# The last batch group of the dense tower: second layer computed batch-major, output dot product moved to the vector engine, with its small operands kept in the retired `mates` buffer

A Trainium2 kernel in raw Bass, reviewed for correctness before it was run.

## The reference

~~~python
import numpy as np
import jax
import jax.numpy as jnp
def _softmax(x, axis=-1):
    return jax.nn.softmax(x, axis=axis)
def _gelu(x):
    return jax.nn.gelu(x, approximate=True)
def _silu(x):
    return jax.nn.silu(x)
def _sigmoid(x):
    return jax.nn.sigmoid(x)
def _layernorm(x, axis=-1, eps=1e-05):
    m = jnp.mean(x, axis=axis, keepdims=True)
    v = jnp.var(x, axis=axis, keepdims=True)
    return (x - m) / jnp.sqrt(v + eps)
def _scatter_add(tgt, idx, src, axis=0):
    return tgt.at[idx].add(src)
def _segment_sum(src, seg, n):
    return jax.ops.segment_sum(src, seg, n)
kernel_name = 'mk_dlrm_tower_d1_rec_r8_2c91ea'
def setup_inputs(seed: int=0):
    np.random.seed(seed)
    _w = jnp.asarray
    def _rec_inputs():
        import jax
        import jax.numpy as jnp
        _tk = jax.random.key(seed)
        dense_ctx = jax.random.normal(jax.random.fold_in(_tk, 190), (1024, 16), jnp.float32)
        ids = jnp.stack([jax.random.randint(jax.random.fold_in(_tk, 200 + f), (1024,), 0, v, jnp.int32) for f, v in enumerate([1250, 125000, 1000, 125000, 1000, 12500, 1250, 1000, 1000, 125000, 1000, 1000, 1250, 125000, 1000, 12500, 125000, 1000, 1250, 125000, 12500, 1000, 1250, 12500, 12500, 125000, 1000, 1000, 1000, 1250, 12500, 12500])], axis=1)
        tbl_0 = 0.05 * jax.random.normal(jax.random.fold_in(_tk, 500 + 0), (1250, 16), jnp.float32)
        tbl_1 = 0.05 * jax.random.normal(jax.random.fold_in(_tk, 500 + 1), (125000, 16), jnp.float32)
        tbl_2 = 0.05 * jax.random.normal(jax.random.fold_in(_tk, 500 + 2), (1000, 16), jnp.float32)
        tbl_3 = 0.05 * jax.random.normal(jax.random.fold_in(_tk, 500 + 3), (125000, 16), jnp.float32)
        tbl_4 = 0.05 * jax.random.normal(jax.random.fold_in(_tk, 500 + 4), (1000, 16), jnp.float32)
        tbl_5 = 0.05 * jax.random.normal(jax.random.fold_in(_tk, 500 + 5), (12500, 16), jnp.float32)
        tbl_6 = 0.05 * jax.random.normal(jax.random.fold_in(_tk, 500 + 6), (1250, 16), jnp.float32)
        tbl_7 = 0.05 * jax.random.normal(jax.random.fold_in(_tk, 500 + 7), (1000, 16), jnp.float32)
        tbl_8 = 0.05 * jax.random.normal(jax.random.fold_in(_tk, 500 + 8), (1000, 16), jnp.float32)
        tbl_9 = 0.05 * jax.random.normal(jax.random.fold_in(_tk, 500 + 9), (125000, 16), jnp.float32)
        tbl_10 = 0.05 * jax.random.normal(jax.random.fold_in(_tk, 500 + 10), (1000, 16), jnp.float32)
        tbl_11 = 0.05 * jax.random.normal(jax.random.fold_in(_tk, 500 + 11), (1000, 16), jnp.float32)
        tbl_12 = 0.05 * jax.random.normal(jax.random.fold_in(_tk, 500 + 12), (1250, 16), jnp.float32)
        tbl_13 = 0.05 * jax.random.normal(jax.random.fold_in(_tk, 500 + 13), (125000, 16), jnp.float32)
        tbl_14 = 0.05 * jax.random.normal(jax.random.fold_in(_tk, 500 + 14), (1000, 16), jnp.float32)
        tbl_15 = 0.05 * jax.random.normal(jax.random.fold_in(_tk, 500 + 15), (12500, 16), jnp.float32)
        tbl_16 = 0.05 * jax.random.normal(jax.random.fold_in(_tk, 500 + 16), (125000, 16), jnp.float32)
        tbl_17 = 0.05 * jax.random.normal(jax.random.fold_in(_tk, 500 + 17), (1000, 16), jnp.float32)
        tbl_18 = 0.05 * jax.random.normal(jax.random.fold_in(_tk, 500 + 18), (1250, 16), jnp.float32)
        tbl_19 = 0.05 * jax.random.normal(jax.random.fold_in(_tk, 500 + 19), (125000, 16), jnp.float32)
        tbl_20 = 0.05 * jax.random.normal(jax.random.fold_in(_tk, 500 + 20), (12500, 16), jnp.float32)
        tbl_21 = 0.05 * jax.random.normal(jax.random.fold_in(_tk, 500 + 21), (1000, 16), jnp.float32)
        tbl_22 = 0.05 * jax.random.normal(jax.random.fold_in(_tk, 500 + 22), (1250, 16), jnp.float32)
        tbl_23 = 0.05 * jax.random.normal(jax.random.fold_in(_tk, 500 + 23), (12500, 16), jnp.float32)
        tbl_24 = 0.05 * jax.random.normal(jax.random.fold_in(_tk, 500 + 24), (12500, 16), jnp.float32)
        tbl_25 = 0.05 * jax.random.normal(jax.random.fold_in(_tk, 500 + 25), (125000, 16), jnp.float32)
        tbl_26 = 0.05 * jax.random.normal(jax.random.fold_in(_tk, 500 + 26), (1000, 16), jnp.float32)
        tbl_27 = 0.05 * jax.random.normal(jax.random.fold_in(_tk, 500 + 27), (1000, 16), jnp.float32)
        tbl_28 = 0.05 * jax.random.normal(jax.random.fold_in(_tk, 500 + 28), (1000, 16), jnp.float32)
        tbl_29 = 0.05 * jax.random.normal(jax.random.fold_in(_tk, 500 + 29), (1250, 16), jnp.float32)
        tbl_30 = 0.05 * jax.random.normal(jax.random.fold_in(_tk, 500 + 30), (12500, 16), jnp.float32)
        tbl_31 = 0.05 * jax.random.normal(jax.random.fold_in(_tk, 500 + 31), (12500, 16), jnp.float32)
        _rk = jax.random.fold_in(_tk, 7)
        W_top1 = 0.0693375 * jax.random.normal(jax.random.fold_in(_tk, 801), (208, 512), jnp.float32)
        W_top2 = 0.0441942 * jax.random.normal(jax.random.fold_in(_tk, 802), (512, 256), jnp.float32)
        W_top3 = 0.0625 * jax.random.normal(jax.random.fold_in(_tk, 803), (256, 1), jnp.float32)
        b_top1 = jnp.zeros((512,), jnp.float32)
        b_top2 = jnp.zeros((256,), jnp.float32)
        return (dense_ctx, ids, tbl_0, tbl_1, tbl_2, tbl_3, tbl_4, tbl_5, tbl_6, tbl_7, tbl_8, tbl_9, tbl_10, tbl_11, tbl_12, tbl_13, tbl_14, tbl_15, tbl_16, tbl_17, tbl_18, tbl_19, tbl_20, tbl_21, tbl_22, tbl_23, tbl_24, tbl_25, tbl_26, tbl_27, tbl_28, tbl_29, tbl_30, tbl_31, W_top1, b_top1, W_top2, b_top2, W_top3)
    dense_ctx, ids, tbl_0, tbl_1, tbl_2, tbl_3, tbl_4, tbl_5, tbl_6, tbl_7, tbl_8, tbl_9, tbl_10, tbl_11, tbl_12, tbl_13, tbl_14, tbl_15, tbl_16, tbl_17, tbl_18, tbl_19, tbl_20, tbl_21, tbl_22, tbl_23, tbl_24, tbl_25, tbl_26, tbl_27, tbl_28, tbl_29, tbl_30, tbl_31, W_top1, b_top1, W_top2, b_top2, W_top3 = _rec_inputs()
    def _L0_rec_setup():
        import jax, jax.numpy as jnp
        import numpy as np
        B, M, D = (2048, 32, 16)
        LAYERS = [64, 64, 64]
        key = jax.random.key(seed)
        ks = jax.random.split(key, 4)
        inp = {'embeddings': jax.random.normal(ks[0], (B, M, D), dtype=jnp.float32)}
        hk_1 = M
        for i, hk in enumerate(LAYERS):
            scale = (2.0 / (M * hk_1 + hk)) ** 0.5
            inp[f'W{i}'] = jax.random.normal(ks[i + 1], (M, hk_1, hk), dtype=jnp.float32) * scale
            hk_1 = hk
        return inp
    _L0_rec_all = _L0_rec_setup()
    _L0_rec_in = {k: v for k, v in _L0_rec_all.items() if k in ('W0', 'W1', 'W2')}
    del _L0_rec_all
    return {'dense_ctx': dense_ctx, 'ids': ids, 'tbl_0': tbl_0, 'tbl_1': tbl_1, 'tbl_2': tbl_2, 'tbl_3': tbl_3, 'tbl_4': tbl_4, 'tbl_5': tbl_5, 'tbl_6': tbl_6, 'tbl_7': tbl_7, 'tbl_8': tbl_8, 'tbl_9': tbl_9, 'tbl_10': tbl_10, 'tbl_11': tbl_11, 'tbl_12': tbl_12, 'tbl_13': tbl_13, 'tbl_14': tbl_14, 'tbl_15': tbl_15, 'tbl_16': tbl_16, 'tbl_17': tbl_17, 'tbl_18': tbl_18, 'tbl_19': tbl_19, 'tbl_20': tbl_20, 'tbl_21': tbl_21, 'tbl_22': tbl_22, 'tbl_23': tbl_23, 'tbl_24': tbl_24, 'tbl_25': tbl_25, 'tbl_26': tbl_26, 'tbl_27': tbl_27, 'tbl_28': tbl_28, 'tbl_29': tbl_29, 'tbl_30': tbl_30, 'tbl_31': tbl_31, 'W_top1': W_top1, 'b_top1': b_top1, 'W_top2': W_top2, 'b_top2': b_top2, 'W_top3': W_top3, 'L0_rec_W0': _L0_rec_in['W0'], 'L0_rec_W1': _L0_rec_in['W1'], 'L0_rec_W2': _L0_rec_in['W2']}
def reference(dense_ctx, ids, tbl_0, tbl_1, tbl_2, tbl_3, tbl_4, tbl_5, tbl_6, tbl_7, tbl_8, tbl_9, tbl_10, tbl_11, tbl_12, tbl_13, tbl_14, tbl_15, tbl_16, tbl_17, tbl_18, tbl_19, tbl_20, tbl_21, tbl_22, tbl_23, tbl_24, tbl_25, tbl_26, tbl_27, tbl_28, tbl_29, tbl_30, tbl_31, W_top1, b_top1, W_top2, b_top2, W_top3, L0_rec_W0, L0_rec_W1, L0_rec_W2):
    import jax
    import jax.numpy as jnp
    def _L0_rec_ref(embeddings, W0, W1, W2):
        import jax, jax.numpy as jnp
        import numpy as np
        B, M, D = (2048, 32, 16)
        LAYERS = [64, 64, 64]
        x0 = embeddings
        xk = x0
        outs = []
        for W in (W0, W1, W2):
            xk = jax.nn.relu(jnp.einsum('bmd,bhd,mhk->bkd', x0, xk, W))
            outs.append(jnp.sum(xk, axis=2))
        return jnp.concatenate(outs, axis=1)
    e = jnp.stack([tbl_0[ids[:, 0]], tbl_1[ids[:, 1]], tbl_2[ids[:, 2]], tbl_3[ids[:, 3]], tbl_4[ids[:, 4]], tbl_5[ids[:, 5]], tbl_6[ids[:, 6]], tbl_7[ids[:, 7]], tbl_8[ids[:, 8]], tbl_9[ids[:, 9]], tbl_10[ids[:, 10]], tbl_11[ids[:, 11]], tbl_12[ids[:, 12]], tbl_13[ids[:, 13]], tbl_14[ids[:, 14]], tbl_15[ids[:, 15]], tbl_16[ids[:, 16]], tbl_17[ids[:, 17]], tbl_18[ids[:, 18]], tbl_19[ids[:, 19]], tbl_20[ids[:, 20]], tbl_21[ids[:, 21]], tbl_22[ids[:, 22]], tbl_23[ids[:, 23]], tbl_24[ids[:, 24]], tbl_25[ids[:, 25]], tbl_26[ids[:, 26]], tbl_27[ids[:, 27]], tbl_28[ids[:, 28]], tbl_29[ids[:, 29]], tbl_30[ids[:, 30]], tbl_31[ids[:, 31]]], axis=1)
    z = _L0_rec_ref(e, L0_rec_W0, L0_rec_W1, L0_rec_W2)
    z = z.reshape(z.shape[0], -1)
    h = jnp.concatenate([z, dense_ctx], axis=1)
    h = jnp.maximum(h @ W_top1 + b_top1, 0.0)
    h = jnp.maximum(h @ W_top2 + b_top2, 0.0)
    y = h @ W_top3
    return y
_drawn_inputs = setup_inputs
def setup_inputs(seed=0):
    import zlib
    import numpy as np
    out = dict(_drawn_inputs(seed))
    spreads = {'b_top1': (0.0, 2.0), 'b_top2': (0.0, 0.8)}
    factors = {'tbl_0': 8.0,
     'tbl_1': 8.0,
     'tbl_2': 8.0,
     'tbl_3': 8.0,
     'tbl_4': 8.0,
     'tbl_5': 8.0,
     'tbl_6': 8.0,
     'tbl_7': 8.0,
     'tbl_8': 8.0,
     'tbl_9': 8.0,
     'tbl_10': 8.0,
     'tbl_11': 8.0,
     'tbl_12': 8.0,
     'tbl_13': 8.0,
     'tbl_14': 8.0,
     'tbl_15': 8.0,
     'tbl_16': 8.0,
     'tbl_17': 8.0,
     'tbl_18': 8.0,
     'tbl_19': 8.0,
     'tbl_20': 8.0,
     'tbl_21': 8.0,
     'tbl_22': 8.0,
     'tbl_23': 8.0,
     'tbl_24': 8.0,
     'tbl_25': 8.0,
     'tbl_26': 8.0,
     'tbl_27': 8.0,
     'tbl_28': 8.0,
     'tbl_29': 8.0,
     'tbl_30': 8.0,
     'tbl_31': 8.0,
     'L0_rec_W0': 3.688,
     'L0_rec_W1': 8.0,
     'L0_rec_W2': 8.0,
     'dense_ctx': 7.483}
    for name, (base, spread) in spreads.items():
        noise = np.random.default_rng([zlib.crc32(name.encode()), seed]).standard_normal(out[name].shape)
        drawn = base * np.exp(spread * noise) if base else spread * noise
        out[name] = jnp.asarray(drawn.astype(out[name].dtype))
    for name, factor in factors.items():
        out[name] = (out[name] * factor).astype(out[name].dtype)
    return out
~~~

## The kernel before

This version passed the check below.

~~~python
import concourse.bass as bass
from concourse import mybir
from contextlib import ExitStack
COPIES = "CCCCDABDABDABDABCDABCDABCDABCD"
LIST_PARTS = ((0, 16, 0, 5, 3, 4), (0, 16, 1, 16, 4, 4), (0, 16, 0, 18, 4, 3), (0, 8, 1, 0, 1, 4), (8, 8, 1, 4, 3, 4))
LAYER0_TILES = (0, 1, 2, 3, 4)
MATES = 104
def field_of(copy):
    return 8 * "ABCD".index(COPIES[copy // 8]) + copy % 8
def cin_tower_kernel(nc, dense_t, ids, table, first_row, w_top1, b_top1, w_top2, b_top2, w_top3,
                     w0_in, w0_swapped_in, w1_in, w2_in, y_out):
    fp32, i32 = mybir.dt.float32, mybir.dt.int32
    ALU, ACT = mybir.AluOpType, mybir.ActivationFunctionType
    P = 128
    _, PERIODS, GATHERS = ids.shape
    FIELDS = len(first_row)
    EMB = table.shape[1]
    HID = w1_in.shape[2]
    CTX, BATCH = dense_t.shape
    TOP1, TOP2 = w_top1.shape[1], w_top2.shape[1]
    BT = BATCH // PERIODS
    HALF = 512
    PART = HALF // 2
    N = 2 * HALF
    DH = EMB // 2
    QUAD = P // FIELDS
    EMBS = 2
    TILES = FIELDS // QUAD
    STEPS = 2 * TILES
    UNITS = 2
    QUADS = TILES // UNITS
    SUBS = 2 * PERIODS
    L0 = len(LAYER0_TILES)
    RING0 = 5
    GROUPS = [(0, 4), (4, 4)]
    FIRST = [(0, 2), (2, 2), (4, 1), (5, 3)]
    BUFFERS = 3
    LISTS = 3
    RING = 5
    YV = 96
    LENGTH = 8 * len(COPIES)
    LAST = PERIODS - 1
    def streams(j):
        if j == 0:
            return [(1, 0), (1, 1)]
        if j == SUBS - 1:
            return [(2, j - 1), (2, j)]
        return [(1, j + 1), (2, j - 1)]
    def slot_of(layer, s):
        return max(s - 1, 0) if layer == 1 else min(s + 1, SUBS - 1)
    def vector_units(j):
        a, b = streams(j)
        if 1 <= j < SUBS - 1:
            a, b = b, a
        if j == 1:
            return [(*stream, half, u) for half in range(2) for stream in (a, b) for u in range(UNITS)]
        if j == SUBS - 1:
            return [(*stream, half, u) for stream in (a, b) for half in range(2) for u in range(UNITS)]
        return [(*stream, half, u) for half in range(2) for u in range(UNITS) for stream in (a, b)]
    MADE = [unit for j in range(SUBS) for unit in vector_units(j)]
    def made(layer, s, half, u):
        return MADE.index((layer, s, half, u)) + 1
    def pairs_of(j, half, u):
        return 2 * UNITS * j + UNITS * half + u + 1
    def taken(layer, s, half, u):
        j = slot_of(layer, s)
        return pairs_of(j, half, u) if j < SUBS - 1 else made(layer, s, half, u) - pairs_of(j, 0, 0) + 1
    FIELDS_AT = {(0, 3): 2}
    SUM0 = {}
    for q in range(3, PERIODS):
        FIELDS_AT[2 * q - 5, 3] = q
    for q in range(2, PERIODS):
        SUM0[2 * q - 2, 0] = [(k, q) for k in range(3)]
        SUM0[2 * q - 2, 1] = [(k, q) for k in range(3, L0)]
    def stretches(q):
        if q < 2:
            return [(0, GATHERS, 0)]
        if q == 2:
            return [(0, 9, 0), (9, 4, pairs_of(0, 0, 0)), (13, 3, pairs_of(0, 0, 1))]
        if q == 3:
            return [(0, 5, pairs_of(0, 1, 0)), (5, 5, pairs_of(0, 1, 1)), (10, 6, 0)]
        return [(0, 5, 0), (5, 5, pairs_of(2 * q - 6, 0, 1)), (10, 6, 0)]
    TOWER = [(0, 4), (4, 4), (8, 4), (12, 2), (14, 2)]
    TOWER_AT = {(11, 1): (0, 0), (13, 1): (0, 1), (15, 1): (0, 2), (17, 1): (0, 3),
                (19, 1): (1, 0), (21, 1): (1, 1), (23, 1): (1, 2), (25, 1): (1, 3),
                (27, 1): (2, 0), (29, 0): (2, 1), (29, 2): (2, 2), (30, 0): (2, 3),
                (30, 1): (3, 0), (31, 1): (3, 1), (31, 3): (3, 2)}
    def top1_stages(g):
        return 2 if TOWER[g][1] == 4 else 1
    def stages(g):
        return top1_stages(g) + 2
    def stages_before(g):
        return sum(stages(a) for a in range(g))
    def on_vector(q):
        return q < 2
    def made_before(q, k, vector):
        return sum(on_vector(a) == vector for a in range(q + 1) for b in range(L0) if (a, b) < (q, k))
    def slot(q, t):
        return q % BUFFERS * TILES + t
    def wait_for(eng, sem, value):
        if value > 0:
            eng.wait_ge(sem, value)
    with ExitStack() as ctx:
        def sb(name, shape, dt=fp32):
            return ctx.enter_context(nc.sbuf_tensor(name, shape, dt))
        def ps(name, shape):
            return ctx.enter_context(nc.psum_tensor(name, shape, fp32))
        def sem(name):
            return ctx.enter_context(nc.semaphore(name))
        w0 = sb("w0", [P, L0, HID])
        w1 = sb("w1", [P, STEPS, HID])
        w2 = sb("w2", [P, STEPS, HID])
        t1a = sb("t1a", [P, TOP1])
        t1b = sb("t1b", [HID + CTX, TOP1])
        t2 = sb("t2", [P, TOP1 // P, TOP2])
        t3 = sb("t3", [P, TOP2 // P])
        b1 = sb("b1", [P, TOP1 // P])
        b2 = sb("b2", [P, TOP2 // P])
        ident = sb("ident", [P, P])
        idx = sb("idx", [P, PERIODS, GATHERS], i32)
        emb = [sb(f"emb{n}", [P, GATHERS * EMB]) for n in range(EMBS)]
        rows = sb("rows", [P, BUFFERS * TILES, N])
        mates = sb("mates", [P, N])
        prod0 = sb("prod0", [P, RING0, N])
        prod = sb("prod", [P, RING, QUADS, HALF])
        base = prod0[:, 0, 0:GATHERS].bitcast(i32)
        zin12 = [sb(f"zin12{n}", [P, N]) for n in range(2)]
        zin3_field = sb("zin3_field", [HID + FIELDS, N])
        zin3, field = zin3_field[0:HID, :], zin3_field[HID:HID + FIELDS, :]
        za = sb("za", [P, BATCH])
        zb_yv = sb("zb_yv", [P, BATCH])
        zb, yv = zb_yv[0:HID + CTX, :], zb_yv[YV:YV + 1, :]
        h1 = sb("h1", [P, TOP1 // P, 4 * BT])
        h2 = sb("h2", [P, TOP2 // P, 4 * BT])
        w0_swapped = h1[:, :, :].rearrange("p m b -> p (m b)")[:, 0:L0 * HID].rearrange("p (t k) -> p t k", k=HID)
        x1 = [ps(f"x1{n}", [P, HALF]) for n in "ab"]
        x2 = [ps(f"x2{n}", [P, HALF]) for n in "ab"]
        acc = [ps(f"acc{n}", [P, HALF]) for n in "ab"]
        acc0 = ps("acc0", [P, HALF])
        spread = ps("spread", [P, HALF])
        tower = spread
        field_dram = nc.dram_tensor("field_dram", [LISTS, LENGTH, N], fp32, kind="Internal").ap()
        s_w0, s_w0sum, s_w12 = sem("s_w0"), sem("s_w0sum"), sem("s_w12")
        s_top, s_ctx = sem("s_top"), sem("s_ctx")
        s_idx, s_base, s_at = sem("s_idx"), sem("s_base"), sem("s_at")
        s_ident0, s_ident = sem("s_ident0"), sem("s_ident")
        s_gather = [sem(f"s_gather{n}") for n in range(EMBS)]
        s_turned, s_field, s_listed = sem("s_turned"), sem("s_field"), sem("s_listed")
        s_mates = sem("s_mates")
        s_rows = [sem(f"s_rows{g}") for g in range(len(GROUPS))]
        s_first = [sem(f"s_first{t}") for t in range(len(FIRST))]
        s_prod0v, s_prod0p = sem("s_prod0v"), sem("s_prod0p")
        s_prod, s_used = sem("s_prod"), sem("s_used")
        s_l0 = sem("s_l0")
        s_x1 = [sem(f"s_x1{n}") for n in "ab"]
        s_x2 = [sem(f"s_x2{n}") for n in "ab"]
        s_z1, s_z2, s_z3 = sem("s_z1"), sem("s_z2"), sem("s_z3")
        s_half12, s_half3 = sem("s_half12"), sem("s_half3")
        s_za, s_zb = sem("s_za"), sem("s_zb")
        s_tower, s_act, s_y = sem("s_tower"), sem("s_act"), sem("s_y")
        def tower_cols(g):
            first, count = TOWER[g]
            return slice(first * BT, (first + count) * BT)
        def sums_alone(s):
            return acc0 if s % 2 else acc[1]
        def last_group(g):
            return g == len(TOWER) - 1
        def top1_sums(g, j):
            width = TOWER[g][1] * BT
            return (spread, acc[0], *x2)[j][:, 0:width] if last_group(g) else tower[:, j * width:(j + 1) * width]
        def x_of(layer, s):
            return x2 if (layer, s) == (1, 1) else x1 if layer == 1 or s == SUBS - 1 else x2
        block = ctx.enter_context(nc.Block())
        @block.sync
        def _(sp):
            def list_fields(q):
                sp.wait_ge(s_field, q + 1)
                if q >= LISTS:
                    sp.wait_ge(s_prod, made(1, 2 * (q - LISTS), 0, UNITS - 1))
                for j, count, half, first, step, times in LIST_PARTS:
                    to = bass.AP(field_dram.tensor, (q % LISTS * LENGTH + first * 8) * N,
                                 [[HALF, 2 * count], [step * 8 * N, times], [1, HALF]])
                    part = bass.AP(zin3_field[:, :].tensor, (HID + 2 * j) * N + half * HALF,
                                   [[N, 2 * count], [0, times], [1, HALF]])
                    sp.dma_start(to, part).then_inc(s_listed, 16)
                sp.wait_ge(s_listed, (q + 1) * len(LIST_PARTS) * 16)
            def mates_in(q):
                wait_for(sp, s_prod0v, made_before(q, 0, True))
                wait_for(sp, s_prod0p, made_before(q, 0, False))
                part = bass.AP(field_dram.tensor, (q % LISTS * LENGTH + MATES) * N, [[N, P], [1, N]])
                sp.dma_start(mates[:, :], part).then_inc(s_mates, 16)
            def spread_rows(q, t, count, done):
                part = bass.AP(field_dram.tensor, (q % LISTS * LENGTH + t) * N, [[N, P], [1, count * N]])
                to = slot(q, t)
                sp.dma_start(rows[:, to:to + count, :], part).then_inc(done, 16)
            def rows_in(q, g):
                t, count = GROUPS[g]
                if q >= BUFFERS:
                    sp.wait_ge(s_prod, made(2, 2 * (q - BUFFERS) + 1, 1, g))
                wait_for(sp, s_rows[g], (q - 1) * 16)
                spread_rows(q, t, count, s_rows[g])
            sp.dma_start(idx[:, :, :], ids).then_inc(s_idx, 16)
            sp.dma_start(w0[:, :, :], w0_in).then_inc(s_w0, 16)
            sp.dma_start(w0_swapped, w0_swapped_in).then_inc(s_w0, 16)
            for w, w_in in ((w1, w1_in), (w2, w2_in)):
                sp.dma_start(w[:, :, :], w_in).then_inc(s_w12, 16)
            sp.dma_start(t1a[:, :], w_top1[0:P, :]).then_inc(s_top, 16)
            sp.dma_start(t1b[:, :], w_top1[P:, :]).then_inc(s_top, 16)
            sp.dma_start(t2[:, :, :], w_top2.rearrange("(t p) n -> p t n", p=P)).then_inc(s_top, 16)
            sp.dma_start(t3[:, :], w_top3.rearrange("(t p) o -> p (t o)", p=P),
                         allow_slow_non_contiguous=True).then_inc(s_top, 16)
            sp.dma_start(b1[:, :], b_top1.rearrange("(t p) -> p t", p=P),
                         allow_slow_non_contiguous=True).then_inc(s_top, 16)
            sp.dma_start(b2[:, :], b_top2.rearrange("(t p) -> p t", p=P),
                         allow_slow_non_contiguous=True).then_inc(s_top, 16)
            sp.dma_start(zb[HID:HID + CTX, :], dense_t).then_inc(s_ctx, 16)
            list_fields(0)
            mates_in(0)
            for g, (t, count) in enumerate(FIRST):
                spread_rows(0, t, count, s_first[g])
            for q in range(1, PERIODS):
                list_fields(q)
                mates_in(q)
                for g in range(len(GROUPS)):
                    rows_in(q, g)
            for g in range(len(TOWER)):
                sp.wait_ge(s_act, stages_before(g + 1))
                sp.dma_start(y_out[tower_cols(g), :].rearrange("b o -> o b"), yv[:, tower_cols(g)]).then_inc(s_y, 16)
            sp.wait_ge(s_y, len(TOWER) * 16)
        @block.gpsimd
        def _(pool):
            nc.gpsimd.memset(ident[:, :], 0.0).then_inc(s_ident0, 1)
            pool.wait_ge(s_ident0, 1)
            nc.gpsimd.affine_select(out=ident[:, :], in_=ident[:, :], compare_op=ALU.not_equal, fill=1.0,
                                    base=0, pattern=[[-1, P]], channel_multiplier=1).then_inc(s_ident, 1)
            def gather(q, halved=None):
                if q < PERIODS:
                    wait_for(pool, s_turned, q - EMBS + 1)
                for n, (first, count, pairs) in enumerate(stretches(q)):
                    if n == 2 and halved is not None:
                        halve(halved)
                    if q < PERIODS:
                        wait_for(pool, s_used, pairs)
                        for j in range(first, first + count):
                            pool.indirect_dma_start(
                                out=emb[q % EMBS][:, j * EMB:(j + 1) * EMB], out_offset=None, in_=table,
                                in_offset=bass.IndirectOffsetOnAxis(ap=idx[:, q, j:j + 1], axis=0)
                            ).then_inc(s_gather[q % EMBS], 16)
            def product0(q, k):
                t = LAYER0_TILES[k]
                if k == 0:
                    pool.wait_ge(s_mates, (q + 1) * 16)
                for g, (start, _) in enumerate(GROUPS):
                    if t == start:
                        pool.wait_ge(s_rows[g], q * 16)
                wait_for(pool, s_l0, q * L0 + k - RING0 + 1)
                nc.gpsimd.tensor_tensor(prod0[:, (q * L0 + k) % RING0, :], rows[:, slot(q, t), :], mates[:, :],
                                        ALU.mult).then_inc(s_prod0p, 1)
            def add_halves(z, done):
                by_d = z.rearrange("k (b d) -> k b d", d=EMB)
                nc.gpsimd.tensor_tensor(by_d[:, :, 0:DH], by_d[:, :, 0:DH], by_d[:, :, DH:EMB], ALU.add).then_inc(done, 1)
            def halve(q):
                p = q - 2
                pool.wait_ge(s_z1, p + 1)
                pool.wait_ge(s_z2, 2 * p + 2)
                add_halves(zin12[p % 2][:, :], s_half12)
                if p >= 1:
                    pool.wait_ge(s_z3, 2 * p)
                    add_halves(zin3, s_half3)
            pool.wait_ge(s_at, 1)
            gather(0)
            pool.wait_ge(s_turned, 1)
            gather(1)
            pool.wait_ge(s_l0, L0)
            gather(2)
            for q in range(2, PERIODS):
                gather(q + 1, q)
                for k in range(L0):
                    product0(q, k)
            halve(PERIODS)
            halve(PERIODS + 1)
        @block.vector
        def _(dve):
            for f, row in enumerate(first_row):
                part = slice(f // GATHERS * BT, (f // GATHERS + 1) * BT)
                last = nc.vector.memset(base[part, f % GATHERS:f % GATHERS + 1], row)
            last.then_inc(s_base, 1)
            dve.wait_ge(s_base, 1)
            dve.wait_ge(s_idx, 16)
            base_row = base.rearrange("q (o j) -> q o j", o=1).to_broadcast([P, PERIODS, GATHERS])
            nc.vector.tensor_tensor(idx[:, :, :], idx[:, :, :], base_row, ALU.add).then_inc(s_at, 1)
            dve.wait_ge(s_w0, 32)
            nc.vector.tensor_tensor(w0[:, :, :], w0[:, :, :], w0_swapped, ALU.add).then_inc(s_w0sum, 1)
            def rows_wait(q, t):
                if q == 0:
                    for g, (start, _) in enumerate(FIRST):
                        if t == start:
                            dve.wait_ge(s_first[g], 16)
                else:
                    for g, (start, _) in enumerate(GROUPS):
                        if t == start:
                            dve.wait_ge(s_rows[g], q * 16)
            def product0(q, k):
                t = LAYER0_TILES[k]
                if k == 0:
                    dve.wait_ge(s_mates, (q + 1) * 16)
                rows_wait(q, t)
                wait_for(dve, s_l0, q * L0 + k - RING0 + 1)
                nc.vector.tensor_tensor(prod0[:, (q * L0 + k) % RING0, :], rows[:, slot(q, t), :], mates[:, :],
                                        ALU.mult).then_inc(s_prod0v, 1)
            def outer(layer, s, half, u):
                n = made(layer, s, half, u) - 1
                q, c = s // 2, s % 2
                if (layer, half, c) == (1, 0, 0):
                    for t in range(QUADS * u, QUADS * (u + 1)):
                        rows_wait(q, t)
                if u == 0:
                    dve.wait_ge((s_x1 if layer == 1 else s_x2)[half], s + 1)
                if n >= RING:
                    dve.wait_ge(s_used, taken(*MADE[n - RING]))
                at = slot(q, QUADS * u)
                xs = x_of(layer, s)[half][:, :].rearrange("q (o n) -> q o n", o=1).to_broadcast([P, QUADS, HALF])
                nc.vector.tensor_tensor(prod[:, n % RING, :, :], rows[:, at:at + QUADS, c * HALF:(c + 1) * HALF], xs,
                                        ALU.mult).then_inc(s_prod, 1)
            def sum_d(to, z, count, done):
                nc.vector.tensor_reduce(to, z[:, :].rearrange("k (b d) -> k b d", d=EMB)[:, :, 0:count],
                                        mybir.AxisListType.X, ALU.add).then_inc(done, 1)
            def sum12(p):
                dve.wait_ge(s_half12, p + 1)
                sum_d(za[:, p * BT:(p + 1) * BT], zin12[p % 2], DH, s_za)
            def sum3(p):
                if p < LAST:
                    dve.wait_ge(s_half3, p + 1)
                else:
                    dve.wait_ge(s_z3, 2 * p + 2)
                sum_d(zb[0:HID, p * BT:(p + 1) * BT], zin3, DH if p < LAST else EMB, s_zb)
            for k in range(L0):
                product0(0, k)
            for j in range(SUBS):
                for i, unit in enumerate(vector_units(j)):
                    outer(*unit)
                    if j % 2 == 1:
                        if i == 5:
                            sum12(j // 2)
                        if i == 6 and j > 1:
                            sum3(j // 2 - 1)
                if j == 0:
                    for k in range(L0):
                        product0(1, k)
            sum3(LAST)
        @block.tensor
        def _(pe):
            def turn_fields(q, towers):
                wait_for(pe, s_field, q)
                wait_for(pe, s_act, towers)
                pe.wait_ge(s_gather[q % EMBS], (q // EMBS + 1) * GATHERS * 16)
                by_d = emb[q % EMBS][:, :].rearrange("b (n d) -> b d n", d=DH)
                for d in range(DH):
                    part = slice(d % QUAD * FIELDS, (d % QUAD + 1) * FIELDS)
                    mm = nc.tensor.matmul(spread[part, d // QUAD * P:(d // QUAD + 1) * P], by_d[:, d, :], ident[:, :],
                                          start=True, stop=True)
                mm.then_inc(s_turned, 1)
            def contract(to, w, operand, first, last):
                for c in range(2):
                    mm = nc.tensor.matmul(to[c * HID:(c + 1) * HID, :], w, operand[:, c * HALF:(c + 1) * HALF],
                                          start=first, stop=last)
                return mm
            def layer0(k, q):
                if on_vector(q):
                    pe.wait_ge(s_prod0v, made_before(q, k, True) + 1)
                else:
                    pe.wait_ge(s_prod0p, made_before(q, k, False) + 1)
                if k == 0:
                    wait_for(pe, s_x1[1], 2 * q)
                    wait_for(pe, s_z1, q)
                contract(acc0, w0[:, k, :], prod0[:, (q * L0 + k) % RING0, :], k == 0, k == L0 - 1).then_inc(s_l0, 1)
            def outer(j, half, u):
                units = [(*stream, half, u) for stream in streams(j)]
                pe.wait_ge(s_prod, max(made(*unit) for unit in units))
                if (half, u) == (0, 0) and j >= 2:
                    pe.wait_ge(s_x2[1], j)
                for i in range(QUADS):
                    step = half * TILES + QUADS * u + i
                    for side, (layer, s, _, _) in enumerate(units):
                        mm = nc.tensor.matmul(acc[j % 2][side * HID:(side + 1) * HID, :],
                                              (w1 if layer == 1 else w2)[:, step, :],
                                              prod[:, (made(layer, s, half, u) - 1) % RING, i, :],
                                              start=(step == 0), stop=(step == STEPS - 1))
                mm.then_inc(s_used, 1)
            def outer_alone(s, half, u):
                n = made(2, s, half, u) - 1
                pe.wait_ge(s_prod, n + 1)
                if (half, u) == (0, 0):
                    if s % 2 == 0:
                        pe.wait_ge(s_x2[1], SUBS - 1)
                    else:
                        pe.wait_ge(s_z1, PERIODS)
                for i in range(QUADS):
                    step = half * TILES + QUADS * u + i
                    for c in range(2):
                        mm = nc.tensor.matmul(sums_alone(s)[c * HID:(c + 1) * HID, 0:PART],
                                              w2[:, step, :], prod[:, n % RING, i, c * PART:(c + 1) * PART],
                                              start=(step == 0), stop=(step == STEPS - 1))
                mm.then_inc(s_used, 1)
            def tower_step(g, stage, fields):
                first, count = TOWER[g]
                width = count * BT
                cols = tower_cols(g)
                parts = TOP1 // P // top1_stages(g)
                wait_for(pe, s_act, stages_before(g) + stage)
                pe.wait_ge(s_field, fields)
                if stage < top1_stages(g):
                    m = [slice((parts * stage + j) * P, (parts * stage + j + 1) * P) for j in range(parts)]
                    pe.wait_ge(s_za, first + count)
                    if last_group(g):
                        pe.wait_ge(s_z2, SUBS)
                        pe.wait_ge(s_z3, SUBS - 2)
                        for j in range(parts):
                            nc.tensor.matmul(top1_sums(g, j), t1a[:, m[j]], za[:, cols], start=True, stop=False)
                    pe.wait_ge(s_zb, first + count)
                    for j in range(parts):
                        if not last_group(g):
                            nc.tensor.matmul(top1_sums(g, j), t1a[:, m[j]], za[:, cols], start=True, stop=False)
                        mm = nc.tensor.matmul(top1_sums(g, j), t1b[:, m[j]], zb[:, cols], start=False, stop=True)
                elif stage == top1_stages(g):
                    for j in range(TOP2 // P):
                        for k in range(TOP1 // P):
                            mm = nc.tensor.matmul(tower[:, j * width:(j + 1) * width], t2[:, k, j * P:(j + 1) * P],
                                                  h1[:, k, 0:width], start=(k == 0), stop=(k == TOP1 // P - 1))
                else:
                    for k in range(TOP2 // P):
                        mm = nc.tensor.matmul(tower[0:1, 0:width], t3[:, k:k + 1], h2[:, k, 0:width],
                                              start=(k == 0), stop=(k == TOP2 // P - 1))
                mm.then_inc(s_tower, 1)
            pe.wait_ge(s_ident, 1)
            turn_fields(0, 0)
            pe.wait_ge(s_w0sum, 1)
            for k in range(L0):
                layer0(k, 0)
            turn_fields(1, 0)
            pe.wait_ge(s_w12, 32)
            pe.wait_ge(s_top, 6 * 16)
            pe.wait_ge(s_ctx, 16)
            towers, turned = 0, 2
            for j in range(SUBS):
                for i in range(2 * UNITS if j < SUBS - 1 else 4 * UNITS):
                    if j < SUBS - 1:
                        outer(j, i // UNITS, i % UNITS)
                    else:
                        outer_alone(*vector_units(j)[i][1:])
                    if (j, i) == (0, 2 * UNITS - 1):
                        for k in range(L0):
                            layer0(k, 1)
                    if (j, i) in TOWER_AT:
                        g, stage = TOWER_AT[j, i]
                        tower_step(g, stage, turned)
                        towers += 1
                    if (j, i) in FIELDS_AT:
                        turn_fields(FIELDS_AT[j, i], towers)
                        turned += 1
                    for k, q in SUM0.get((j, i), []):
                        layer0(k, q)
            for stage in range(stages(len(TOWER) - 1)):
                tower_step(len(TOWER) - 1, stage, turned)
        @block.scalar
        def _(act):
            def fields_out(q):
                act.wait_ge(s_turned, q + 1)
                wait_for(act, s_listed, q * len(LIST_PARTS) * 16)
                by_d = field[:, :].rearrange("n (f g d b) -> n d g f b", f=2, g=DH // QUAD, b=BT)
                turned = spread[:, 0:2 * P].rearrange("q (g f b) -> q g f b", f=2, b=BT)
                for d in range(QUAD):
                    last = nc.scalar.activation(by_d[:, d, :, :, :], turned[d * FIELDS:(d + 1) * FIELDS, :, :, :], ACT.Copy)
                last.then_inc(s_field, 1)
            def relu_twice(to, src, done):
                for h in range(2):
                    last = nc.scalar.activation(to[h * HID:(h + 1) * HID, :], src, ACT.Relu)
                last.then_inc(done, 1)
            def relu_changed_over(to, src, done):
                for block in range(P // FIELDS):
                    of = (block + 1) % 2 * FIELDS
                    last = nc.scalar.activation(to[block * FIELDS:(block + 1) * FIELDS, :], src[of:of + FIELDS, :],
                                                ACT.Relu)
                last.then_inc(done, 1)
            def relu_by_d(to, src, c, count):
                by_d = to.rearrange("k (b d) -> k d b", d=EMB)
                return nc.scalar.activation(by_d[:, c * count:(c + 1) * count, :], src.rearrange("k (d b) -> k d b", b=BT),
                                            ACT.Relu)
            def layer0_of(s):
                return acc0[s % 2 * HID:(s % 2 + 1) * HID, :]
            def stream_of(layer, s):
                j = slot_of(layer, s)
                side = streams(j).index((layer, s))
                return acc[j % 2][side * HID:(side + 1) * HID, :]
            def input1(s, half):
                if s >= 2:
                    act.wait_ge(s_prod, made(1, 0 if s == 2 else s - 1, half, UNITS - 1))
                if half == 0:
                    act.wait_ge(s_l0, (s // 2 + 1) * L0)
                    relu_twice(x_of(1, s)[0], layer0_of(s), s_x1[0])
                else:
                    relu_changed_over(x_of(1, s)[1], layer0_of(s), s_x1[1])
            def input2(s, half):
                act.wait_ge(s_used, taken(1, s, 1, UNITS - 1))
                last = (1, 1) if s == 0 else (1, s) if s == SUBS - 1 else (2, s - 1)
                act.wait_ge(s_prod, made(*last, half, UNITS - 1))
                if half == 0:
                    relu_twice(x_of(2, s)[0], stream_of(1, s), s_x2[0])
                else:
                    relu_changed_over(x_of(2, s)[1], stream_of(1, s), s_x2[1])
            def z1(q):
                if q >= 2:
                    act.wait_ge(s_za, q - 1)
                for c in range(2):
                    last = relu_by_d(zin12[q % 2][0:HID, :], layer0_of(2 * q + c), c, DH)
                last.then_inc(s_z1, 1)
            def z2(s):
                act.wait_ge(s_used, taken(1, s, 1, UNITS - 1))
                relu_by_d(zin12[s // 2 % 2][HID:P, :], stream_of(1, s), s % 2, DH).then_inc(s_z2, 1)
            def z3(s):
                act.wait_ge(s_used, taken(2, s, 1, UNITS - 1))
                wait_for(act, s_zb, s // 2)
                if slot_of(2, s) < SUBS - 1:
                    last = relu_by_d(zin3, stream_of(2, s), s % 2, DH)
                else:
                    for c in range(2):
                        last = relu_by_d(zin3, sums_alone(s)[c * HID:(c + 1) * HID, 0:PART], s % 2 * 2 + c, DH // 2)
                last.then_inc(s_z3, 1)
            def tower_step(g, stage):
                width = TOWER[g][1] * BT
                parts = TOP1 // P // top1_stages(g)
                act.wait_ge(s_tower, stages_before(g) + stage + 1)
                if stage < top1_stages(g):
                    for j in range(parts):
                        m = parts * stage + j
                        done = nc.scalar.activation(h1[:, m, 0:width], top1_sums(g, j), ACT.Relu,
                                                    bias=b1[:, m:m + 1])
                elif stage == top1_stages(g):
                    for j in range(TOP2 // P):
                        done = nc.scalar.activation(h2[:, j, 0:width], tower[:, j * width:(j + 1) * width], ACT.Relu,
                                                    bias=b2[:, j:j + 1])
                else:
                    done = nc.scalar.activation(yv[:, tower_cols(g)], tower[0:1, 0:width], ACT.Copy)
                done.then_inc(s_act, 1)
            fields_out(0)
            input1(0, 0)
            input1(1, 0)
            fields_out(1)
            input1(0, 1)
            input1(1, 1)
            z1(0)
            act.wait_ge(s_top, 6 * 16)
            input2(0, 0)
            input2(0, 1)
            input1(2, 0)
            fields_out(2)
            input1(2, 1)
            z1(1)
            z2(0)
            z2(1)
            for j in range(1, SUBS):
                if j >= 2:
                    input2(j - 1, 1)
                    if j < SUBS - 1:
                        input1(j + 1, 1)
                    if j == SUBS - 1:
                        input2(j, 0)
                        input2(j, 1)
                    z2(j)
                    z3(j - 2)
                    if (j - 1, 3) in FIELDS_AT:
                        fields_out(FIELDS_AT[j - 1, 3])
                    if j % 2 == 1 and j < SUBS - 1:
                        z1(j // 2 + 1)
                if j < SUBS - 1:
                    input2(j, 0)
                if j < SUBS - 2:
                    input1(j + 2, 0)
                for i in range(4 * UNITS):
                    if (j, i) in TOWER_AT:
                        tower_step(*TOWER_AT[j, i])
            z3(SUBS - 2)
            z3(SUBS - 1)
            for stage in range(stages(len(TOWER) - 1)):
                tower_step(len(TOWER) - 1, stage)
def kernel(**inputs):
    import numpy as np
    import concourse.bacc as bacc
    from concourse.bass_utils import run_bass_kernel_spmd
    nc = bacc.Bacc("TRN2", target_bir_lowering=False, num_devices=1)
    given = dict(inputs)
    given["dense_t"] = np.asarray(given.pop("dense_ctx")).T
    fields = np.asarray(given["ids"]).shape[1]
    tables = [np.asarray(given.pop(f"tbl_{f}")) for f in range(fields)]
    given["table"] = np.concatenate(tables)
    first_row = [sum(len(t) for t in tables[:f]) for f in range(fields)]
    given["ids"] = np.asarray(given["ids"]).reshape(16, 64, 2, 16).transpose(2, 1, 0, 3).reshape(128, 16, 16)
    p, s = np.arange(128)[:, None], np.arange(16)[None, :]
    m = np.array([[field_of(a + t) for t in range(8)] for a in range(128)])
    h = p % 32 + 32 * ((p // 32 + s // 8) % 2)
    for name in ("L0_rec_W1", "L0_rec_W2"):
        given[name] = np.asarray(given[name])[np.tile(m, 2), h]
    w0 = np.asarray(given.pop("L0_rec_W0"))
    given["w0"], given["w0_swapped"] = np.zeros((2, 128, len(LAYER0_TILES), w0.shape[2]), w0.dtype)
    seen = set()
    for k, tile in enumerate(LAYER0_TILES):
        for q in range(128):
            a, b = field_of(q + MATES), m[q, tile]
            if (a, b) not in seen:
                given["w0"][q, k] = w0[a, b]
                if a != b:
                    given["w0_swapped"][q, k] = w0[b, a]
                seen |= {(a, b), (b, a)}
    assert len(seen) == w0.shape[0] * w0.shape[1]
    arrays, aps = {}, {}
    for name, value in given.items():
        a = np.ascontiguousarray(value)
        arrays[f"in_{name}"] = a
        aps[name] = nc.dram_tensor(f"in_{name}", a.shape, mybir.dt.from_np(a.dtype), kind="ExternalInput").ap()
    batch = inputs["ids"].shape[0]
    y = nc.dram_tensor("out_y", (batch, 1), mybir.dt.float32, kind="ExternalOutput").ap()
    cin_tower_kernel(nc, aps["dense_t"], aps["ids"], aps["table"], first_row,
                     aps["W_top1"], aps["b_top1"], aps["W_top2"], aps["b_top2"], aps["W_top3"],
                     aps["w0"], aps["w0_swapped"], aps["L0_rec_W1"], aps["L0_rec_W2"], y)
    return run_bass_kernel_spmd(nc, [arrays], core_ids=[0]).results[0]["out_y"]
~~~

## The change

The last tower group sits on the kernel's tail, so the change shortens that chain. Each of the four `h1` blocks gets its own semaphore steps, so the second layer starts on a block as soon as its ReLU is done. The second layer comes out with batch on partitions in `acc[1]`, its bias preloaded by a ones-by-`b2_row` matmul. One vector instruction then does ReLU, the multiply by the broadcast `w_top3` and the sum over 256 units, and a DMA writes the resulting column to `y_out`. The broadcast row, bias row, ones and result reuse `mates` after its last product.

~~~diff
--- before.py
+++ after.py
@@ -131,15 +131,18 @@
         zb_yv = sb("zb_yv", [P, BATCH])
         zb, yv = zb_yv[0:HID + CTX, :], zb_yv[YV:YV + 1, :]
         h1 = sb("h1", [P, TOP1 // P, 4 * BT])
         h2 = sb("h2", [P, TOP2 // P, 4 * BT])
+        w3_row, b2_row = mates[:, 0:TOP2], mates[0:1, TOP2:2 * TOP2]
+        ones, y_last = mates[0:1, HALF:HALF + P], mates[:, HALF + P:HALF + P + 1]
         w0_swapped = h1[:, :, :].rearrange("p m b -> p (m b)")[:, 0:L0 * HID].rearrange("p (t k) -> p t k", k=HID)
         x1 = [ps(f"x1{n}", [P, HALF]) for n in "ab"]
         x2 = [ps(f"x2{n}", [P, HALF]) for n in "ab"]
         acc = [ps(f"acc{n}", [P, HALF]) for n in "ab"]
         acc0 = ps("acc0", [P, HALF])
         spread = ps("spread", [P, HALF])
         tower = spread
+        top2_last = acc[1]
         field_dram = nc.dram_tensor("field_dram", [LISTS, LENGTH, N], fp32, kind="Internal").ap()
         s_w0, s_w0sum, s_w12 = sem("s_w0"), sem("s_w0sum"), sem("s_w12")
         s_top, s_ctx = sem("s_top"), sem("s_ctx")
         s_idx, s_base, s_at = sem("s_idx"), sem("s_base"), sem("s_at")
@@ -157,8 +160,10 @@
         s_z1, s_z2, s_z3 = sem("s_z1"), sem("s_z2"), sem("s_z3")
         s_half12, s_half3 = sem("s_half12"), sem("s_half3")
         s_za, s_zb = sem("s_za"), sem("s_zb")
         s_tower, s_act, s_y = sem("s_tower"), sem("s_act"), sem("s_y")
+        s_wide, s_ones = sem("s_wide"), sem("s_ones")
+        s_last1, s_last_h1, s_last2, s_last_y = sem("s_last1"), sem("s_last_h1"), sem("s_last2"), sem("s_last_y")
         def tower_cols(g):
             first, count = TOWER[g]
             return slice(first * BT, (first + count) * BT)
         def sums_alone(s):
@@ -222,11 +227,16 @@
                 list_fields(q)
                 mates_in(q)
                 for g in range(len(GROUPS)):
                     rows_in(q, g)
-            for g in range(len(TOWER)):
+            sp.wait_ge(s_prod0p, (PERIODS - 2) * L0)
+            sp.dma_start(w3_row, bass.AP(w_top3.tensor, w_top3.offset, [[0, P], [1, TOP2]])).then_inc(s_wide, 16)
+            sp.dma_start(b2_row, b_top2.rearrange("(o n) -> o n", o=1)).then_inc(s_wide, 16)
+            for g in range(len(TOWER) - 1):
                 sp.wait_ge(s_act, stages_before(g + 1))
                 sp.dma_start(y_out[tower_cols(g), :].rearrange("b o -> o b"), yv[:, tower_cols(g)]).then_inc(s_y, 16)
+            sp.wait_ge(s_last_y, 1)
+            sp.dma_start(y_out[tower_cols(len(TOWER) - 1), :], y_last).then_inc(s_y, 16)
             sp.wait_ge(s_y, len(TOWER) * 16)
         @block.gpsimd
         def _(pool):
             nc.gpsimd.memset(ident[:, :], 0.0).then_inc(s_ident0, 1)
@@ -276,8 +286,10 @@
             for q in range(2, PERIODS):
                 gather(q + 1, q)
                 for k in range(L0):
                     product0(q, k)
+            pool.wait_ge(s_prod0p, (PERIODS - 2) * L0)
+            nc.gpsimd.memset(ones, 1.0).then_inc(s_ones, 1)
             halve(PERIODS)
             halve(PERIODS + 1)
         @block.vector
         def _(dve):
@@ -347,8 +359,12 @@
                 if j == 0:
                     for k in range(L0):
                         product0(1, k)
             sum3(LAST)
+            dve.wait_ge(s_wide, 32)
+            dve.wait_ge(s_last2, 1)
+            nc.vector.scalar_tensor_tensor(w3_row, top2_last[:, 0:TOP2], 0.0, w3_row, ALU.max, ALU.mult,
+                                           accum_out=y_last).then_inc(s_last_y, 1)
         @block.tensor
         def _(pe):
             def turn_fields(q, towers):
                 wait_for(pe, s_field, q)
@@ -411,17 +427,11 @@
                 pe.wait_ge(s_field, fields)
                 if stage < top1_stages(g):
                     m = [slice((parts * stage + j) * P, (parts * stage + j + 1) * P) for j in range(parts)]
                     pe.wait_ge(s_za, first + count)
-                    if last_group(g):
-                        pe.wait_ge(s_z2, SUBS)
-                        pe.wait_ge(s_z3, SUBS - 2)
-                        for j in range(parts):
-                            nc.tensor.matmul(top1_sums(g, j), t1a[:, m[j]], za[:, cols], start=True, stop=False)
                     pe.wait_ge(s_zb, first + count)
                     for j in range(parts):
-                        if not last_group(g):
-                            nc.tensor.matmul(top1_sums(g, j), t1a[:, m[j]], za[:, cols], start=True, stop=False)
+                        nc.tensor.matmul(top1_sums(g, j), t1a[:, m[j]], za[:, cols], start=True, stop=False)
                         mm = nc.tensor.matmul(top1_sums(g, j), t1b[:, m[j]], zb[:, cols], start=False, stop=True)
                 elif stage == top1_stages(g):
                     for j in range(TOP2 // P):
                         for k in range(TOP1 // P):
@@ -431,8 +441,32 @@
                     for k in range(TOP2 // P):
                         mm = nc.tensor.matmul(tower[0:1, 0:width], t3[:, k:k + 1], h2[:, k, 0:width],
                                               start=(k == 0), stop=(k == TOP2 // P - 1))
                 mm.then_inc(s_tower, 1)
+            def last_tower(g, fields):
+                first, count = TOWER[g]
+                cols = tower_cols(g)
+                m = [slice(j * P, (j + 1) * P) for j in range(TOP1 // P)]
+                pe.wait_ge(s_act, stages_before(g))
+                pe.wait_ge(s_field, fields)
+                pe.wait_ge(s_za, first + count)
+                pe.wait_ge(s_z2, SUBS)
+                pe.wait_ge(s_z3, SUBS - 2)
+                for j in range(TOP1 // P):
+                    nc.tensor.matmul(top1_sums(g, j), t1a[:, m[j]], za[:, cols], start=True, stop=False)
+                pe.wait_ge(s_z3, SUBS - 1)
+                pe.wait_ge(s_wide, 32)
+                pe.wait_ge(s_ones, 1)
+                nc.tensor.matmul(top2_last[:, 0:TOP2], ones, b2_row, start=True, stop=False)
+                pe.wait_ge(s_zb, first + count)
+                for j in range(TOP1 // P):
+                    nc.tensor.matmul(top1_sums(g, j), t1b[:, m[j]], zb[:, cols], start=False,
+                                     stop=True).then_inc(s_last1, 1)
+                for k in range(TOP1 // P):
+                    pe.wait_ge(s_last_h1, k + 1)
+                    mm = nc.tensor.matmul(top2_last[:, 0:TOP2], h1[:, k, 0:count * BT], t2[:, k, :], start=False,
+                                          stop=(k == TOP1 // P - 1))
+                mm.then_inc(s_last2, 1)
             pe.wait_ge(s_ident, 1)
             turn_fields(0, 0)
             pe.wait_ge(s_w0sum, 1)
             for k in range(L0):
@@ -459,10 +493,9 @@
                         turn_fields(FIELDS_AT[j, i], towers)
                         turned += 1
                     for k, q in SUM0.get((j, i), []):
                         layer0(k, q)
-            for stage in range(stages(len(TOWER) - 1)):
-                tower_step(len(TOWER) - 1, stage, turned)
+            last_tower(len(TOWER) - 1, turned)
         @block.scalar
         def _(act):
             def fields_out(q):
                 act.wait_ge(s_turned, q + 1)
@@ -580,10 +613,12 @@
                     if (j, i) in TOWER_AT:
                         tower_step(*TOWER_AT[j, i])
             z3(SUBS - 2)
             z3(SUBS - 1)
-            for stage in range(stages(len(TOWER) - 1)):
-                tower_step(len(TOWER) - 1, stage)
+            for j in range(TOP1 // P):
+                act.wait_ge(s_last1, j + 1)
+                nc.scalar.activation(h1[:, j, 0:TOWER[-1][1] * BT], top1_sums(len(TOWER) - 1, j), ACT.Relu,
+                                     bias=b1[:, j:j + 1]).then_inc(s_last_h1, 1)
 def kernel(**inputs):
     import numpy as np
     import concourse.bacc as bacc
     from concourse.bass_utils import run_bass_kernel_spmd
~~~

## The check

The check is the build for the chip, then a run in the instruction-level simulator with its race detector on. The run must end, and the outputs must be finite and agree with the reference within bounds. The ways it can end:

A. it passes
B. a data race: two accesses to the same memory (SBUF, PSUM or DRAM) that nothing orders, a PSUM bank conflict among them
C. a semaphore race: a wait that different increments can meet, or an increment or clear that is not ordered with a wait and can change what the wait sees
D. deadlock or hang: instructions wait on each other for ever, whether the build finds the cycle, the simulator stops, or the run times out
E. NaN or inf turns up in an output or on the way
F. wrong values: finite, but they differ from the reference by more than the check allows
G. a read of memory that was never written or still holds another tile's data, or an access out of bounds
H. the build refuses the kernel: no space, an operand or instruction that the hardware rules do not allow, or a check of the builder such as low-precision accumulation
I. the chip stops the program with an error

## The review, before the run

**`mates` reuse.** This is the largest new hazard. The old readers are the vector products for periods 0 and 1 and the pool products for periods 2 to 15.
- Pool increments `s_prod0p` 14 × 5 = 70 times in all. SP waits `sp.wait_ge(s_prod0p, (PERIODS - 2) * L0)`, which is 70, before both new DMAs.
- The vector reads were closed earlier: `mates_in(2)` waits for `s_prod0v` at 10.
- The last old DMA into `mates` is ordered too, because pool waited for `s_mates` at 256 before the products of period 15.
- Pool's `memset(ones, 1.0)` sits behind its own wait for 70, so it follows pool's own reads.

The four views share no columns: 0:256, 256:512, 512:640 and 640:641. The vector write of `y_last` follows `s_wide` ≥ 32, which follows the SP wait and so every pool read. PE waits for `s_wide` at 32 and `s_ones` at 1 before the bias matmul. Both `s_wide` waits ask for the full total of two DMAs, so a partial count cannot meet them.

**`acc[1]` as `top2_last`.** Its last contents are the layer-2 sums of s=30, since `sums_alone(30)` is `acc[1]`. Its last reader is `z3(30)`, the 31st increment of `s_z3`, and PE waits `pe.wait_ge(s_z3, SUBS - 1)`, which is 31. The layer-1 reader of s=30 is covered by `s_z2` ≥ 32. The bias matmul opens the group with `start=True` over 128 partitions. By the Trainium skill's PSUM page that clears the bits of the bank on all four quadrants. The four later matmuls add to the same 128 × 256 region, and no other group opens in that bank.

**Other banks.** `top1_sums(4, j)` uses `spread`, `acc[0]`, `x2[0]` and `x2[1]`. The waits for `s_act` = 15, `s_z2` = 32 and `s_z3` = 30 are kept. The vector reads of `x2` are closed by the `s_prod` waits in `outer_alone`. While ScalarE reads block j, PE writes either another top1 bank or `acc[1]`, so no bank is shared. The vector reads `acc[1]` only after `s_last2`.

**`h1`.** Group 3's second layer read it, and ScalarE has already waited on that stage's `s_tower`. Each new block is written after `s_last1` ≥ j+1 and read after `s_last_h1` ≥ k+1.

**Counts and progress.** `stages_before(4)` is 4+4+4+3 = 15, and nothing now waits for 18. `s_y` gets 4 + 1 DMAs, 80 in all, and the final wait asks for 80. SP's wait for 70 depends only on period 15's products, which end before j=28. Pool's memset precedes its final two `halve` calls and waits only for its own earlier products. `z3(30)`, `z3(31)` and `sum3(LAST)` need nothing from `last_tower`. No cycle exists.

**Layout.** The stationary `h1[:, k, 0:128]` and moving `t2[:, k, :]` give [128 batch, 256 units], summed over k. `ones` is [1, 128] and `b2_row` is [1, 256], both on partition 0. The result column matches `y_out[896:1024, :]`. The `w_top3` source repeats with step 0 on partitions, which a DMA source in DRAM may do. All is fp32.

**Least trust.** The doubtful place is `scalar_tensor_tensor(w3_row, top2_last[:, 0:TOP2], 0.0, w3_row, ALU.max, ALU.mult, accum_out=y_last)`. It must sum the products and overwrite `y_last`. If the accumulator folded with the second operator or added to old `mates` data, the last 128 rows would be wrong. An accumulator that is read out afterwards suggests an overwrite. Only one tensor input is in PSUM, and the output coincides exactly with `in1`, which is safe elementwise. The [128, 1] store has 4-byte rows but a last dimension of one element, so it should not need the slow-transfer flag.

Chances: A 86%, B 3%, C 1%, D 1%, E 1%, F 4%, G 1%, H 3%, I 0%.

Forecast: A

## The result

The version passed the check. It also gave the right result on a Trainium2 chip.

## Which parts matter

Each of these was run through the same check:

- the change without its part at lines 226 to 280 (from `for g in range(len(TOWER)):`) of the kernel before: deadlocked ("DeadlockException: Deadlock detected! / simulate(): machine quiescent with 9 timeline(s) still parked — deadlock: /   core 0 I-2195: parked on SemWait { wait: SyncWait { sync_type: semaphore, id: 141, ant_name: Some("s_wide"), wait_mode: sem_ge_imm, wait_value: Some(32), wait_reg: None }, receive_overhead_ns: 11 }")

## Why

The change moves small operands into storage that earlier work used, so it holds because each reuse waits for the last old access.

**`mates`.** Pool runs 14 periods × 5 = 70 products that read it. SP waits `sp.wait_ge(s_prod0p, (PERIODS - 2) * L0)`, which is 70, before the DMAs into `w3_row` and `b2_row`. Pool waits for the same 70 before `nc.gpsimd.memset(ones, 1.0)`. The vector engine's products of periods 0 and 1 were closed earlier, because `mates_in(2)` waits for `s_prod0v` at 10. The columns 0:256, 256:512, 512:640 and 640:641 do not overlap. A smaller count in SP's wait would have let a DMA overwrite columns that Pool still reads. Not run.

**`acc[1]`.** The layer-2 sums of s=30 sit there, and `z3(30)` reads them last and makes the 31st increment of `s_z3`. PE has `pe.wait_ge(s_z3, SUBS - 1)`, which is 31, before the bias matmul. With `SUBS - 2` the matmul could write the bank while ScalarE reads it. Not run. The bias matmul has `start=True` over all 128 partitions and 256 columns, and the four later ones have `start=False`. The Trainium skill's page "PSUM — Partial Sum Buffer" says that such a first matmul clears the written-bits of its bank and quadrants, and that later matmuls then add.

**Semaphores.** `s_wide` is raised only by SP's two DMAs, to 32. In code order those DMAs follow SP's wait for 70 and precede its output stores. The waiters are PE, in `last_tower` before the bias matmul, and the vector engine, after `sum3(LAST)`. SP's wait for 70 does not depend on either of those two waits.

The run without the part at lines 226 to 280 bears on this. Its span starts at SP's output loop and, by the hunk headers, reaches Pool's added lines just before line 280. It ended with an instruction "parked on SemWait" for `s_wide`, value 32. In that run PE and the vector engine still contained their waits, and no instruction was left to raise `s_wide`. The message does not name the engine that it quotes.

The old SP loop would also have waited for `stages_before(5)`, which is 18. ScalarE now makes only 4+4+4+3 = 15 increments of `s_act`. The loop over `len(TOWER) - 1` is therefore needed by count, and the separate wait on `s_last_y` orders the last store after the instruction that writes `y_last`. That edit was not run alone.

**`h1`.** Each block has its own step: `s_last1` at j+1 before ScalarE writes it, then `s_last_h1` at k+1 before PE uses it. Group 3's read of `h1` ended earlier, since ScalarE waited for that stage's `s_tower`.

**The fused output.** `scalar_tensor_tensor` reads one input from PSUM and one from SBUF, and writes over `w3_row` exactly. The pass and the right result on the chip show that `accum_out` delivers the needed sum within the bounds. The code does not say how it treats the old content of `y_last`.

The runs do not isolate the waits on `s_prod0p`, `s_z3`, `s_ones` or `s_last_h1`. Their need rests on reading. No time is shown, so the evidence does not settle whether the tail became shorter.

## On a chip

This version gave the right result on a Trainium2 chip, as stated with the result; how many executes that covers is not shown. A simulator pass alone would leave open the actual engine timing around `acc[1]`, where the Trainium skill's page "PSUM — Partial Sum Buffer" says that two engines accessing one bank and quadrant at the same time raise an error and can return wrong data. The speed on the chip is not shown.

## The review in hindsight

The forecast was right. It rested mainly on two counts, which no run isolates: `s_prod0p` reaching 70 before anything new is written to `mates`, and `s_z3` reaching 31 before the bias matmul takes `acc[1]`. The review also found that `stages_before(4)` is 15 and that nothing waits for 18 any more, and that both `s_wide` waits ask for the full total. The run with a part left out parked on that very semaphore.

One step is loose. The review says that period 15's products "end before j=28". `SUM0` places their consumption at (28, 0) and (28, 1), so the last two need only be ready after the second step of j=28. PE cannot pass that point without them, so the conclusion stands.

The place given the least trust, `accum_out=y_last`, was left as an inference ("suggests an overwrite"). Nothing in the code could settle it, and the forecast kept 4% for wrong values in all. The result settled it for this use.

## What to carry to other kernels

When retired storage is given new contents, list every old reader and writer on every engine and check, semaphore by semaphore, that the first new write is ordered after the last of them; here that includes 70 on `s_prod0p` and 10 on `s_prod0v` for `mates`, and 31 on `s_z3` for `acc[1]`. When a stage leaves a common path, recount the semaphores it used to raise and every wait that named their old total. Pair each new wait with the instructions that raise it: the wait quoted from the deadlocked run above is one whose increments were left out. For a PSUM bank taken over by a new accumulation group, check that the first matmul covers the whole region, that it is ordered after the bank's last reader and writer, and that no other group is open in the same bank and quadrants.
